# Group-norm prologue: all per-group column-sum reductions on the scalar engine

A Trainium2 kernel in raw Bass, reviewed for correctness before it was run.

## The reference

~~~python
import numpy as np
import jax
import jax.numpy as jnp
def _softmax(x, axis=-1):
    return jax.nn.softmax(x, axis=axis)
def _gelu(x):
    return jax.nn.gelu(x, approximate=True)
def _silu(x):
    return jax.nn.silu(x)
def _sigmoid(x):
    return jax.nn.sigmoid(x)
def _layernorm(x, axis=-1, eps=1e-5):
    m = jnp.mean(x, axis=axis, keepdims=True)
    v = jnp.var(x, axis=axis, keepdims=True)
    return (x - m) / jnp.sqrt(v + eps)
def _scatter_add(tgt, idx, src, axis=0):
    return tgt.at[idx].add(src)
def _segment_sum(src, seg, n):
    return jax.ops.segment_sum(src, seg, n)
kernel_name = 'mk_conv_preact_d2_conv_nchw32_e1a23c'
def setup_inputs(seed: int = 0):
    np.random.seed(seed)
    _w = jnp.asarray
    def _rec_inputs():
        import jax
        import jax.numpy as jnp
        _gk = jax.random.key(seed)
        x = -7.109e-05 + 0.9999 * jax.random.normal(jax.random.fold_in(_gk, 1), (8, 32, 512, 512), jnp.float32)
        return x
    x = _rec_inputs()
    def _L0_conv_setup():
        import jax, jax.numpy as jnp
        import numpy as np
        from jax import lax
        MAXV = 127.0
        def _quantize_per_tensor(t):
            s = jnp.max(jnp.abs(t))
            q = jnp.clip(jnp.round(t * (MAXV / s)), -MAXV, MAXV)
            return (q, s)
        key = jax.random.key(seed)
        k1, k2, k3 = jax.random.split(key, 3)
        x = jax.random.normal(k1, (8, 32, 512, 512), dtype=jnp.float32)
        weight = jax.random.normal(k2, (32, 32, 3, 3), dtype=jnp.float32) * 0.06
        bias = jax.random.normal(k3, (32,), dtype=jnp.float32) * 0.05
        return {'x': x, 'weight': weight, 'bias': bias}
    _L0_conv_all = _L0_conv_setup()
    _L0_conv_in = {k: v for k, v in _L0_conv_all.items() if k in ('weight', 'bias', )}
    del _L0_conv_all
    def _L1_conv_setup():
        import jax, jax.numpy as jnp
        import numpy as np
        B, DV, NX, NY = (8, 32, 256, 256)
        KX, KY = (16, 16)
        key = jax.random.key(seed)
        k1, k2, k3 = jax.random.split(key, 3)
        x = jax.random.normal(k1, (B, DV, NX, NY), dtype=jnp.float32)
        R_real = jax.random.uniform(k2, (DV, DV, 2 * KX, KY), dtype=jnp.float32)
        R_imag = jax.random.uniform(k3, (DV, DV, 2 * KX, KY), dtype=jnp.float32)
        return {'x': x, 'R_real': R_real, 'R_imag': R_imag}
    _L1_conv_all = _L1_conv_setup()
    _L1_conv_in = {k: v for k, v in _L1_conv_all.items() if k in ('R_real', 'R_imag', )}
    del _L1_conv_all
    return {
        "x": x,
        "L0_conv_weight": _L0_conv_in["weight"],
        "L0_conv_bias": _L0_conv_in["bias"],
        "L1_conv_R_real": _L1_conv_in["R_real"],
        "L1_conv_R_imag": _L1_conv_in["R_imag"],
    }
def reference(x, L0_conv_weight, L0_conv_bias, L1_conv_R_real, L1_conv_R_imag):
    import jax
    import jax.numpy as jnp
    def _L0_conv_ref(x, weight, bias):
        import jax, jax.numpy as jnp
        import numpy as np
        from jax import lax
        MAXV = 127.0
        def _quantize_per_tensor(t):
            s = jnp.max(jnp.abs(t))
            q = jnp.clip(jnp.round(t * (MAXV / s)), -MAXV, MAXV)
            return (q, s)
        qx, sx = _quantize_per_tensor(x)
        qw, sw = _quantize_per_tensor(weight)
        out = lax.conv_general_dilated(qx, qw, window_strides=(1, 1), padding=((1, 1), (1, 1)), dimension_numbers=('NCHW', 'OIHW', 'NCHW'))
        out = out * (sx * sw / (MAXV * MAXV))
        return out + bias.reshape(1, -1, 1, 1)
    def _L1_conv_ref(x, R_real, R_imag):
        import jax, jax.numpy as jnp
        import numpy as np
        B, DV, NX, NY = (8, 32, 256, 256)
        KX, KY = (16, 16)
        nX, nY = (x.shape[-2], x.shape[-1])
        kX = R_real.shape[2] // 2
        kY = R_real.shape[3]
        xf = jnp.fft.rfft2(x, norm='ortho')
        ix = jnp.concatenate([jnp.arange(kX), nX - kX + jnp.arange(kX)])
        xc = xf[:, :, ix, :kY]
        R = jax.lax.complex(R_real, R_imag)
        y = jnp.einsum('ijab,ejab->eiab', R, xc)
        out_f = jnp.zeros_like(xf).at[:, :, ix, :kY].set(y)
        return jnp.fft.irfft2(out_f, s=(nX, nY), norm='ortho')
    def _gn(v, G=16, eps=1e-5):
        B_, C_, H_, W_ = v.shape
        g = v.reshape(B_, G, C_ // G, H_, W_)
        m = jnp.mean(g, axis=(2, 3, 4), keepdims=True)
        s = jnp.var(g, axis=(2, 3, 4), keepdims=True)
        return ((g - m) / jnp.sqrt(s + eps)).reshape(v.shape)
    def _ln_c(v, eps=1e-6):
        m = jnp.mean(v, axis=1, keepdims=True)
        s = jnp.var(v, axis=1, keepdims=True)
        return (v - m) / jnp.sqrt(s + eps)
    def _ln_t(v, eps=1e-5):
        m = jnp.mean(v, axis=-1, keepdims=True)
        s = jnp.var(v, axis=-1, keepdims=True)
        return (v - m) / jnp.sqrt(s + eps)
    def _to_tokens(v):
        B_, C_, H_, W_ = v.shape
        return v.reshape(B_, C_, H_ * W_).transpose(0, 2, 1)
    def _from_tokens(t, like):
        B_, C_, H_, W_ = like.shape
        return t.transpose(0, 2, 1).reshape(B_, C_, H_, W_)
    x = x + _L0_conv_ref(_gn(x), L0_conv_weight, L0_conv_bias)
    x = x + _L1_conv_ref(_gn(x), L1_conv_R_real, L1_conv_R_imag)
    return x
_drawn_inputs = setup_inputs
def setup_inputs(seed=0):
    import zlib
    import numpy as np
    out = dict(_drawn_inputs(seed))
    spreads = {}
    factors = {}
    for name, (base, spread) in spreads.items():
        noise = np.random.default_rng([zlib.crc32(name.encode()), seed]).standard_normal(out[name].shape)
        drawn = base * np.exp(spread * noise) if base else spread * noise
        out[name] = jnp.asarray(drawn.astype(out[name].dtype))
    for name, factor in factors.items():
        out[name] = (out[name] * factor).astype(out[name].dtype)
    return out
~~~

## The kernel before

This version passed the check below.

Parts that the change does not touch are left out, as marked.

~~~python
import numpy as np
import concourse.bass as bass
from concourse import mybir
from contextlib import ExitStack
F32 = mybir.dt.float32
BF16 = mybir.dt.bfloat16
I16 = mybir.dt.int16
ALU = mybir.AluOpType
ACT = mybir.ActivationFunctionType
AXX = mybir.AxisListType.X
ds = bass.ds
C = 32
HW = 512
GC = 2
NG = C // GC
KM = 16
NJ = 4
MAGIC = 12582912.0
QMAX = 127.0
EPS = 1e-5
WP = HW + 4
NS = KM + 1
NK = 2 * NS
def build(nc, x, wt, bias, rt, eh, ew, gj, ei, ident, mean, gsel, bsel, comb, gsum, gbc, pavg, negm, out):
    B = x.shape[0]
    NT = B * NG
    GT = B * C
    FT = GC * HW * HW // 128
    NCH = HW // 16
    T = B * NCH
    SL = 8
    XS = 9
    TB = NCH
    HF = 2 * HW
    FC = NJ * HW
    x1 = nc.dram_tensor("x1_scratch", [B, C, HW, HW], F32, kind="Internal").ap()
# ... lines 37 to 42 left out
    with ctx:
        def sb(name, shape, dt=F32):
            return ctx.enter_context(nc.sbuf_tensor(name, shape, dt))
        def sem(name):
            return ctx.enter_context(nc.semaphore(name))
# ... lines 48 to 63 left out
        negm_s = sb("negm_s", [128, C])
        part = sb("part", [128, NT])
        comb_s = sb("comb_s", [128, 128])
        gsum_s = sb("gsum_s", [128, 128])
# ... lines 68 to 70 left out
        stat = sb("stat", [128, 4 * NT])
        ssq = sb("ssq", [128, 2 * TB])
        wst = sb("wst", [128, 2 * 3 * C])
        wq = sb("wq", [128, 2 * 3 * C], BF16)
        qedge = sb("qedge", [128, WP], BF16)
        bcol = sb("bcol", [128, 1])
        btab = sb("btab", [128, 2])
        brow = sb("brow", [1, C])
        dc = sb("dc", [128, 2])
        st4 = sb("st4", [128, 4])
        ssum = sb("ssum", [128, 1])
        sc = sb("sc", [128, 40])
        qtab = sb("qtab", [128, 4 * B])
        rhs_t = sb("rhs_t", [NT, 2 * B])
        ps = [ctx.enter_context(nc.psum_tensor(f"ps{k}", [128, 2048], F32)) for k in range(2)]
        def bank(k, p=128):
            return ps[k // 4][0:p, (k % 4) * 512:(k % 4 + 1) * 512]
        junk_a = area[:, 0:HW]
        sqs = area[:, FT:3 * FT].rearrange("p (s f) -> p s f", s=2)
        gj_stage = area[:, 3 * FT:3 * FT + NJ * 3 * 128]
        qn = 16 * WP // 2
        q = area[:, 0:qn].bitcast(BF16).rearrange("p (g w) -> p g w", g=16)
        qs = area[:, qn:2 * qn].bitcast(BF16).rearrange("p (g w) -> p g w", g=16)
        u = area[:, 2 * qn:2 * qn + FC].bitcast(I16).rearrange("p (s f) -> p s f", s=2)
        xt = area[:, 2 * qn + FC:2 * qn + 3 * FC].rearrange("p (s v f) -> p s v f", s=2, v=4)
        junk_q = area[:, 2 * qn + 3 * FC:2 * qn + 3 * FC + FC // 2].bitcast(BF16)
        def rows_bank(b, n):
            return bank(5) if b == B - 1 and n % 2 else bank(7)
        vt = mixb[:].rearrange("p (g c k) -> p g c k", g=8, c=C)
        vrows = vbuf[:].rearrange("p (t c) -> p c t", c=C)
        dky = dbuf[:].rearrange("p (c y) -> p y c", c=C)
        tmix = area[0:2 * KM, 0:GT * 64]
        r_s = ring[:, 4 * FC:8 * FC].rearrange("p (m i) -> p m i", i=C)
        def xslot(k):
            return ring[:, k * FC:(k + 1) * FC]
        NGS = 7
        def gslot(k):
            return ring[:, k * FT:(k + 1) * FT] if k < 4 else (vbuf, mixb, x2)[k - 4][:, 0:FT]
        x2v = x2[:, 0:KM * KM * 2 * B].rearrange("p (m c) -> p m c", c=2 * B)
        z12 = x2[:, 0:HW].bitcast(BF16).rearrange("p (s w) -> p s w", s=2)
        z13 = x2[:, HW:2 * HW].bitcast(BF16).rearrange("p (s w) -> p s w", s=2)
        z23 = x2[:, 2 * HW:4 * HW].rearrange("p (s w) -> p s w", s=2)
        x2o = x2[:, 0:KM * KM * 2 * B].rearrange("p (k y v b) -> p b y k v", k=KM, y=KM, v=2)
        def eslot(k):
            return xslot(k)
        def mixv(n, half, ri):
            return bank(2 * (n % 2) + half)[:, 0:32 * B].rearrange("p (y r b) -> p r b y", y=KM, r=2)[:, ri]
        ymix_v = ymix.rearrange("p (s h o b r y) -> p s h o b r y", s=2, h=2, o=2, b=B, r=2)
        def turnv(o):
            return ps[1][:, 1024 * o:1024 * o + B // 4 * 128].rearrange("p (s g i) -> p s i g", s=B // 4, g=4)
        def tmixv(n, half, o, k):
            x0 = 16 * half + 4 * n
            return tmix.rearrange("p (s k i o x) -> p o k s i x", k=4, i=C, o=2, s=B // 4)[:, o, k, :, :, x0:x0 + 4]
        s_const = sem("constants_landed")
        s_rl = sem("r_landed")
        s_g_in = [sem(f"group_landed{k}") for k in range(NGS)]
        s_cols = sem("group_column_sums_done")
        s_asum = sem("act_sum_done")
        s_dsum = sem("dve_sum_done")
        s_mean = sem("group_mean_done")
        s_nmean = sem("negmean_copied")
        s_sq = sem("squares_done")
        s_max = sem("largest_square_done")
        s_ones = sem("ones_done")
        s_dch = sem("dve_chain")
        s_f1p = sem("f1_pe")
        s_f1d = sem("f1_dve")
        s_f1a = sem("f1_act")
        s_wst0 = sem("weights_cleared")
        s_wl = sem("weights_landed")
        s_x_in = [sem(f"chunk_landed{k}") for k in range(XS)]
        s_x_out = [sem(f"chunk_stored{k}") for k in range(XS)]
        s_u = sem("scaled_done")
        s_r = sem("rounded_done")
        s_q = sem("quantised_done")
        s_qt = sem("quantise_tables_ready")
        s_ua = sem("scaled_first_half")
        s_conv = sem("conv_half_done")
        s_ev = sem("x1_half_done")
        s_ss = sem("x1_squares_done")
        s_t = sem("x1_transposed")
        s_te = sem("x1_transposed_copied")
        s_w = sem("w_transform_done")
        s_ve = sem("w_transform_copied")
        s_vt = sem("w_transform_turned")
        s_vte = sem("w_transform_turned_copied")
        s_hs = sem("h_transform_done")
        s_dd = sem("h_transform_copied")
        s_x0 = sem("dc_spectrum_done")
        s_dc = sem("dc_and_square_sums_ready")
        s_st = sem("group_sums_spread")
        s_vr = sem("x1_variance_ready")
        s_rt = sem("x1_root_ready")
        s_x2 = sem("spectrum_done")
        s_x2e = sem("spectrum_scaled")
        s_bz = sem("bias_in_z")
        s_mx = sem("mixed")
        s_mev = sem("mixed_copied_vector")
        s_mea = sem("mixed_copied_scalar")
        s_mt = sem("mixed_transposed")
        s_mtv = sem("mixed_transposed_copied_vector")
        s_mta = sem("mixed_transposed_copied_scalar")
        s_e_in = [sem(f"x1_landed{k}") for k in range(SL)]
        s_e_out = [sem(f"out_stored{k}") for k in range(SL)]
        s_tz = sem("z_weights_done")
        s_z = sem("z_done")
        s_z1 = sem("z1_done")
        s_z1c = sem("z1_copied")
        s_z23 = sem("z23_done")
        s_z2 = sem("z2_done")
        s_z3 = sem("z3_done")
        s_o = sem("inverse_done")
        s_add = sem("out_done")
        NCONST = 13
        block = ctx.enter_context(nc.Block())
        @block.sync
        def _(sp):
# ... lines 188 to 202 left out
            for t in range(XS):
                if t < 8 and t % 2 == 0:
                    sp.wait_ge(s_sq, max(n for n in range(NT) if n % NGS == t // 2) + 1)
                load(t)
# ... lines 207 to 212 left out
                sp.wait_ge(s_x_out[k], len(range(k, T, XS)) * 64)
            last = max(t for t in range(T) if 4 <= t % XS < 8)
            sp.wait_ge(s_t, 2 * (last + 1))
            sp.wait_ge(s_ss, last + 1)
            sp.dma_start(ring[:, 4 * FC:8 * FC], rt).then_inc(s_rl, 16)
            for k in (0, 1, 2, 3, 8):
                sp.wait_ge(s_x_out[k], len(range(k, T, XS)) * 64)
            sp.wait_ge(s_t, 2 * T)
            sp.wait_ge(s_ss, T)
            for k in range(SL):
                if k == 4:
                    sp.wait_ge(s_mx, 4)
                sp.dma_start(eslot(k), x1_chan[k]).then_inc(s_e_in[k], 16)
            with sp.Fori(1, GT // SL) as i:
                for k in range(SL):
                    sp.wait_ge(s_e_out[k], i * 16)
                    sp.dma_start(eslot(k), x1_chan[ds(i * SL + k, 1)].rearrange("o p f -> (o p) f")).then_inc(
                        s_e_in[k], 16)
            for k in range(SL):
                sp.wait_ge(s_e_out[k], (GT // SL) * 16)
        @block.gpsimd
        def _(pool):
            nc.gpsimd.memset(wst[:], 0.0).then_inc(s_wst0, 1)
            pool.wait_ge(s_wst0, 1)
            wm = wst[:].rearrange("p (a v m) -> p a v m", a=2, v=3)
            for a in range(2):
                for kh in range(3):
                    pool.dma_start(wm[32 * (kh + a):32 * (kh + a) + 32, a], wt[:, kh]).then_inc(s_wl, 16)
            for r in range(4):
                pool.dma_start(bcol[32 * r:32 * r + 32, :], bias).then_inc(s_wl, 16)
            pool.dma_start(brow[:], bias.rearrange("c o -> o c")).then_inc(s_wl, 16)
            for t in range(T):
                b, m = divmod(t, TB)
                pool.wait_ge(s_ev, 2 * t + 2)
                for r in range(4):
                    pool.dma_start(x1_rows[b, m, r],
                                   xslot(t % XS)[32 * r:32 * r + 32, :].rearrange("p (g w) -> p g w", g=4)
                                   ).then_inc(s_x_out[t % XS], 16)
        NWL = (6 + 4 + 1) * 16
        def col(k, p=128):
            return sc[0:p, k:k + 1]
        def st(n, c):
            return stat[:, ds(c + n * NT, 1)] if not isinstance(c, int) else stat[:, n * NT + c:n * NT + c + 1]
        @block.scalar
        def _(act):
            def group_sum(n):
                act.wait_ge(s_cols, n + 1)
                act.activation(junk_a, bank(n % 4), ACT.Identity, accum_out=part[:, n:n + 1]).then_inc(s_asum, 1)
            def squares(n):
                act.wait_ge(s_mean, n + 1)
                act.activation(st(1, n), bank(4 + n % 4)[:, 0:1], ACT.Copy).then_inc(s_nmean, 1)
                act.wait_ge(s_nmean, n + 1)
                if n >= 2:
                    act.wait_ge(s_max, n - 1)
                act.activation(sqs[:, n % 2], gslot(n % NGS), ACT.Square, bias=st(1, n),
                               accum_out=st(2, n)).then_inc(s_sq, 1)
            group_sum(0)
            for n in range(NT):
                if n % 2 and n + 1 < NT:
                    group_sum(n + 1)
                squares(n)
            act.wait_ge(s_f1d, 1)
            act.activation(sc[0:NT, 7:9], sc[0:NT, 5:7], ACT.Sqrt).then_inc(s_f1a, 1)
            def scaled(t):
                b = t // TB
                act.wait_ge(s_x_in[t % XS], (t // XS + 1) * 64)
                if t >= 2:
                    act.wait_ge(s_r, t - 1)
                act.activation(u[:, t % 2, 0:HF], xslot(t % XS)[:, 0:HF], ACT.Identity,
                               bias=qtab[:, 2 * B + b:2 * B + b + 1],
                               scale=qtab[:, B + b:B + b + 1]).then_inc(s_ua, 1)
            def turned(t, pair):
                act.wait_ge(s_t, 2 * t + pair + 1)
                if t >= 2 and pair == 0:
                    act.wait_ge(s_w, t - 1)
                for k in range(2):
                    if pair:
                        last = act.activation(xt[:, t % 2, 2 + k], bank(4 + k), ACT.Copy)
                        continue
                    last = act.activation(
                        xt[:, t % 2, 2 * pair:2 * pair + 2].rearrange("p v (g k m) -> p k (v g) m", g=4, k=2)[:, k],
                        bank(4 + k).rearrange("p (s m) -> p s m", m=64), ACT.Copy)
                last.then_inc(s_te, 1)
            def squared(t):
                b, m = divmod(t, TB)
                act.wait_ge(s_ev, 2 * t + 2)
                if t >= 2 * TB and m == 0:
                    act.wait_ge(s_dc, b - 1)
                act.activation(junk_q, xslot(t % XS), ACT.Square, bias=qtab[:, 3 * B + b:3 * B + b + 1],
                               accum_out=ssq[:, (b % 2) * TB + m:(b % 2) * TB + m + 1]).then_inc(s_ss, 1)
            def w_copied(t):
                b, m = divmod(t, TB)
                act.wait_ge(s_w, t + 1)
                if b and m == 3:
                    act.wait_ge(s_vt, 8 * b)
                act.activation(vbuf[:, (m - 3) * 128:(m + 1) * 128], bank(6), ACT.Copy).then_inc(s_ve, 1)
            def rows_copied(b, n):
                act.wait_ge(s_vt, 8 * b + n + 1)
                act.activation(vt[:, :, 4 * n:4 * n + 4, :],
                               rows_bank(b, n).rearrange("p (c g k) -> p g c k", c=4, g=8), ACT.Copy).then_inc(s_vte, 1)
            def h_copied(b):
                act.wait_ge(s_hs, b + 1)
                if b:
                    act.wait_ge(s_x2, b)
                act.activation(dbuf[:], bank(7), ACT.Copy).then_inc(s_dd, 1)
            def root(b):
                act.wait_ge(s_vr, b + 1)
                act.activation(col(7), col(5), ACT.Sqrt).then_inc(s_rt, 1)
            act.wait_ge(s_qt, 1)
            scaled(0)
            for i in range(T + 20):
                b, j = divmod(i - (TB + 5), TB)
                small = i >= TB + 5
                if i + 1 < T:
                    scaled(i + 1)
                if 6 <= i and i - 6 < T and (i - 6) % 4 == 3:
                    w_copied(i - 6)
                if small and j == 6:
                    h_copied(b)
                if small and 1 <= j < 5:
                    rows_copied(b, 2 * j - 1)
                if 4 <= i and i - 4 < T:
                    turned(i - 4, 0)
                    squared(i - 4)
                if small and j < 4:
                    rows_copied(b, 2 * j)
                if 4 <= i and i - 4 < T:
                    turned(i - 4, 1)
                if small and j == 12:
                    root(b)
            def mixed_copy(n):
# ... lines 344 to 346 left out
                yv = ymix_v[:, n % 2, 1]
                act.activation(yv[:, 0, :, 0], mixv(n, 1, 0), ACT.Copy)
                act.activation(yv[:, 0, :, 1], mixv(n, 1, 1), ACT.Copy)
                act.activation(yv[:, 1, :, 0], mixv(n, 1, 1), ACT.Copy)
                act.activation(yv[:, 1, :, 1], mixv(n, 1, 0), ACT.Copy, scale=-1.0).then_inc(s_mea, 1)
            def turned_copy(n, half, o):
                act.wait_ge(s_mt, 4 * n + 2 * half + o + 1)
                act.activation(tmixv(n, half, o, 2), turnv(o)[64:96], ACT.Copy)
                act.activation(tmixv(n, half, o, 3), turnv(o)[96:128], ACT.Copy).then_inc(s_mta, 1)
            mixed_copy(0)
            for n in range(4):
                if n < 3:
                    mixed_copy(n + 1)
                for half in range(2):
                    for o in range(2):
                        turned_copy(n, half, o)
            def z_weights(k, t):
                for o in (0, 64):
                    last = act.activation(yz[0:2 * KM, 128 * (k % 2) + o:128 * (k % 2) + o + 64],
                                          tmix[:, ds(t * 64, 64)], ACT.Copy)
                last.then_inc(s_tz, 1)
            def z_first(k, t):
                act.wait_ge(s_z, t + 1)
                act.activation(z12[:, k % 2], bank(4 + k % 2), ACT.Copy).then_inc(s_z1, 1)
                act.wait_ge(s_z1, t + 1)
                act.activation(z13[0:64, k % 2], z12[0:64, k % 2], ACT.Copy).then_inc(s_z1c, 1)
            def e_store(k, t):
                act.wait_ge(s_add, t * 2 + 2)
                act.dma_start(out_chan[ds(t, 1)].rearrange("o p f -> (o p) f"), eslot(k)).then_inc(s_e_out[k], 16)
            act.wait_ge(s_bz, 1)
            z_weights(0, 0)
            z_weights(1, 1)
            for k in range(SL):
                z_first(k, k)
                if k >= 2:
                    e_store(k - 2, k - 2)
                z_weights(k, k + 2)
            with act.Fori(1, GT // SL - 1) as i:
                for k in range(SL):
                    z_first(k, i * SL + k)
                    e_store((k - 2) % SL, i * SL + (k - 2))
                    z_weights(k, i * SL + (k + 2))
            for k in range(SL):
                t = GT - SL + k
                z_first(k, t)
                e_store((k - 2) % SL, t - 2)
                if t + 2 < GT:
                    z_weights(k, t + 2)
            e_store(6, GT - 2)
            e_store(7, GT - 1)
        @block.vector
        def _(dve):
            chain = [0]
            def link(ins):
                chain[0] += 1
                ins.then_inc(s_dch, 1)
                dve.wait_ge(s_dch, chain[0])
            link(nc.vector.memset(ones_s[:], 1.0))
            def group_sum(n):
                dve.wait_ge(s_cols, n + 1)
                nc.vector.tensor_reduce(part[:, n:n + 1], bank(n % 4), AXX, ALU.add).then_inc(s_dsum, 1)
            def largest(n):
                dve.wait_ge(s_sq, n + 1)
                nc.vector.tensor_reduce(st(3, n), sqs[:, n % 2], AXX, ALU.max).then_inc(s_max, 1)
            dve.wait_ge(s_const, 16 * NCONST)
            link(nc.vector.tensor_copy(gj_s[:], gj_stage))
            for n in range(NT):
                if n:
                    largest(n - 1)
                if n % 2 == 0:
                    group_sum(n + 1)
            largest(NT - 1)
            def newton(n, w):
                v, r, t, y = (sc[0:n, c:c + w] for c in (5, 7, 9, 11))
                link(nc.vector.reciprocal(t, r))
                link(nc.vector.tensor_tensor(y, v, t, ALU.mult))
                link(nc.vector.tensor_tensor(y, y, r, ALU.add))
                link(nc.vector.tensor_scalar(y, y, 0.5, None, ALU.mult))
                link(nc.vector.reciprocal(col(13, n), col(11, n)))
            dve.wait_ge(s_f1p, 1)
            nm, sq, mxs = (bank(0, NT)[:, 128 * n:128 * n + 128] for n in range(3))
            link(nc.vector.tensor_copy(col(1, NT), nm[:, 0:1]))
            link(nc.vector.tensor_reduce(col(2, NT), sq, AXX, ALU.add))
            link(nc.vector.tensor_scalar(col(5, NT), col(2, NT), 1.0 / (128 * FT), EPS, ALU.mult, ALU.add))
            link(nc.vector.tensor_reduce(col(3, NT), mxs, AXX, ALU.max))
            nc.vector.tensor_scalar(col(6, NT), col(3, NT), 1.0e-34, None, ALU.max).then_inc(s_f1d, 1)
            dve.wait_ge(s_f1a, 1)
            newton(NT, 2)
            nc.vector.tensor_tensor(col(15, NT), col(12, NT), col(13, NT), ALU.mult).then_inc(s_f1d, 1)
            dve.wait_ge(s_wl, NWL)
            nc.vector.tensor_reduce(col(16), wst[:], AXX, ALU.max, apply_absolute_value=True).then_inc(s_f1d, 1)
            dve.wait_ge(s_f1p, 2)
            link(nc.vector.tensor_reduce(col(17, 1), bank(1, 1)[:, 0:NT], AXX, ALU.max))
            link(nc.vector.tensor_reduce(col(18, 1), bank(1, 1)[:, 128:256], AXX, ALU.max))
            link(nc.vector.reciprocal(sc[0:1, 20:22], sc[0:1, 17:19]))
            link(nc.vector.tensor_scalar(sc[0:1, 20:22], sc[0:1, 20:22], QMAX, None, ALU.mult))
            link(nc.vector.tensor_tensor(col(22, 1), col(17, 1), col(18, 1), ALU.mult))
            nc.vector.tensor_scalar(col(22, 1), col(22, 1), 1.0 / (QMAX * QMAX), None, ALU.mult).then_inc(s_f1d, 1)
            dve.wait_ge(s_f1p, 3)
            link(nc.vector.tensor_copy(sc[:, 24:27], bank(2)[:, 0:3]))
            link(nc.vector.tensor_tensor(col(27, NT), col(13, NT), col(24, NT), ALU.mult))
            nc.vector.tensor_scalar(rhs_t[:, 0:B], bsel_s[:], col(1, NT), None, ALU.mult)
            nc.vector.tensor_scalar(rhs_t[:, B:2 * B], bsel_s[:], col(27, NT), None, ALU.mult).then_inc(s_f1d, 1)
            link(nc.vector.tensor_scalar(wst[:], wst[:], col(25), None, ALU.mult))
            link(nc.vector.tensor_scalar(wq[:], wst[:], MAGIC, MAGIC, ALU.add, ALU.subtract))
            link(nc.vector.memset(btab[:], 0.0))
            nc.vector.tensor_scalar(btab[0:32, 0:1], bcol[0:32, :], float(HW), None, ALU.mult)
            nc.vector.tensor_scalar(btab[32:64, 1:2], bcol[32:64, :], float(HW), None, ALU.mult)
            link(nc.vector.tensor_scalar(brow[:], brow[:], float(HW), None, ALU.mult))
            dve.wait_ge(s_f1p, 4)
            link(nc.vector.tensor_copy(qtab[:, 0:2 * B], bank(3)[:, 0:2 * B]))
            link(nc.vector.tensor_tensor(qtab[:, 2 * B:3 * B], qtab[:, 0:B], qtab[:, B:2 * B], ALU.mult))
            link(nc.vector.tensor_scalar(qtab[:, 3 * B:4 * B], qtab[:, 0:B], bcol[:, 0:1], None, ALU.add))
            dve.wait_ge(s_sq, NT)
            nc.vector.memset(q[:, :, 0:2], 0.0)
            nc.vector.memset(q[:, :, 2 + HW:WP], 0.0)
            nc.vector.memset(qs[:, :, 0:2], 0.0)
            nc.vector.memset(qs[:, :, 2 + HW:WP], 0.0)
            nc.vector.memset(qedge[:], 0.0).then_inc(s_qt, 1)
            dve.wait_ge(s_qt, 1)
            def quantise(t):
                b, m = divmod(t, TB)
                g0 = 4 * (t % 4)
                dve.wait_ge(s_x_in[t % XS], (t // XS + 1) * 64)
                nc.vector.tensor_scalar(u[:, t % 2, HF:2 * HF], xslot(t % XS)[:, HF:2 * HF], qtab[:, b:b + 1],
                                        qtab[:, B + b:B + b + 1], ALU.add, ALU.mult).then_inc(s_u, 1)
                dve.wait_ge(s_u, t + 1)
                dve.wait_ge(s_ua, t + 1)
                nc.vector.tensor_copy(q[:, g0:g0 + 4, 2:2 + HW],
                                      u[:, t % 2].rearrange("p (g w) -> p g w", g=4)).then_inc(s_r, 1)
# ... lines 477 to 483 left out
                if g0 == 0:
                    nc.vector.tensor_copy(qs[64:128, 0:3, :], q[0:64, 1:4, :]).then_inc(s_q, 1)
                else:
                    nc.vector.tensor_copy(qs[64:128, g0 - 1:g0 + 3, :], q[0:64, g0:g0 + 4, :]).then_inc(s_q, 1)
            def combine(t, h):
                dve.wait_ge(s_conv, 2 * t + h + 1)
                half = xslot(t % XS)[:, h * HF:(h + 1) * HF]
                nc.vector.scalar_tensor_tensor(out=half, in0=ps[0][:, h * HF:(h + 1) * HF], scalar=col(26), in1=half,
                                               op0=ALU.mult, op1=ALU.add).then_inc(s_ev, 1)
            def sums(b):
                dve.wait_ge(s_x0, b + 1)
                dve.wait_ge(s_ss, (b + 1) * TB)
                nc.vector.tensor_reduce(ssum[:], ssq[:, (b % 2) * TB:(b % 2) * TB + TB], AXX, ALU.add)
                nc.vector.tensor_tensor(dc[:], bank(7)[:, 0:2], btab[:], ALU.add).then_inc(s_dc, 1)
            def variance(b):
                dve.wait_ge(s_st, b + 1)
                link(nc.vector.tensor_copy(st4[:], bank(7)[:, 0:4]))
                link(nc.vector.tensor_tensor(col(31), st4[:, 1:2], qtab[:, b:b + 1], ALU.add))
                link(nc.vector.tensor_tensor(col(32), col(31), col(31), ALU.mult))
                link(nc.vector.tensor_scalar(col(33), st4[:, 0:1], 1.0 / (GC * HW * HW), EPS, ALU.mult, ALU.add))
                nc.vector.tensor_tensor(col(5), col(33), col(32), ALU.subtract).then_inc(s_vr, 1)
            def spectrum(b):
# ... lines 506 to 513 left out
            for i in range(T + 20):
                b, j = divmod(i - (TB + 5), TB)
                small = i >= TB + 5
                if 3 <= i and i - 3 < T:
                    combine(i - 3, 0)
                    combine(i - 3, 1)
                if i < T:
                    quantise(i)
                if i == T:
                    nc.vector.memset(qs[64:128, 15, :], 0.0).then_inc(s_q, 1)
                if small and j == 8:
                    sums(b)
                if small and j == 11:
                    variance(b)
                if small and j == 14:
                    spectrum(b)
            def mixed_copy(n):
# ... lines 531 to 538 left out
            def turned_copy(n, half, o):
                dve.wait_ge(s_mt, 4 * n + 2 * half + o + 1)
                nc.vector.tensor_copy(tmixv(n, half, o, 0), turnv(o)[0:32])
                nc.vector.tensor_copy(tmixv(n, half, o, 1), turnv(o)[32:64]).then_inc(s_mtv, 1)
            mixed_copy(0)
            for n in range(4):
                if n < 3:
                    mixed_copy(n + 1)
                for half in range(2):
                    for o in range(2):
                        turned_copy(n, half, o)
            dve.wait_ge(s_mta, 16)
            dve.wait_ge(s_mtv, 16)
            zdc = tmix.rearrange("p (b c x) -> p x b c", b=B, c=C)[0:1, 0]
            nc.vector.tensor_tensor(zdc, zdc, brow[:].rearrange("p (o c) -> p o c", o=1).broadcast_to([1, B, C]),
                                    ALU.add).then_inc(s_bz, 1)
            def z_rest(k, t):
                dve.wait_ge(s_z1, t + 1)
                nc.vector.tensor_tensor(z23[64:128, k % 2], bank(4 + k % 2)[64:128, :], z12[64:128, k % 2],
                                        ALU.subtract).then_inc(s_z23, 1)
                dve.wait_ge(s_z23, t + 1)
                nc.vector.tensor_copy(z12[64:128, k % 2], z23[64:128, k % 2]).then_inc(s_z2, 1)
                dve.wait_ge(s_z2, t + 1)
                nc.vector.tensor_tensor(z13[64:128, k % 2], z23[64:128, k % 2], z12[64:128, k % 2],
                                        ALU.subtract).then_inc(s_z3, 1)
            def add(k, landed, t):
                dve.wait_ge(s_e_in[k], landed)
                for hj in range(2):
                    dve.wait_ge(s_o, t * 2 + (hj + 1))
                    half = eslot(k)[:, hj * 2 * HW:(hj + 1) * 2 * HW]
                    nc.vector.tensor_tensor(half, ps[0][:, hj * 2 * HW:(hj + 1) * 2 * HW], half,
                                            ALU.add).then_inc(s_add, 1)
            for k in range(SL):
                z_rest(k, k)
                if k:
                    add(k - 1, 16, k - 1)
            with dve.Fori(1, GT // SL) as i:
                for k in range(SL):
                    z_rest(k, i * SL + k)
                    add((k - 1) % SL, i * 16 + (16 if k else 0), i * SL + (k - 1))
            add(SL - 1, GT // SL * 16, GT - 1)
        @block.tensor
        def _(pe):
            mm = nc.tensor.matmul
            pe.wait_ge(s_const, 16 * NCONST)
            def column_sums(n):
                pe.wait_ge(s_g_in[n % NGS], (n // NGS + 1) * 32)
                if n >= 4:
                    pe.wait_ge(s_mean, n - 3)
                for j in range(8):
                    g = j % 4
                    last = mm(bank(n % 4)[32 * g:32 * g + 32, :], negm_s[:], gslot(n % NGS)[:, j * HW:(j + 1) * HW],
                              start=(j < 4), stop=(j >= 4))
                last.then_inc(s_cols, 1)
            column_sums(0)
            for n in range(NT):
                if n + 1 < NT:
                    column_sums(n + 1)
                pe.wait_ge(s_dsum if n % 2 else s_asum, n // 2 + 1)
                if n >= 4:
                    pe.wait_ge(s_nmean, n - 3)
                mm(bank(4 + n % 4)[:, 0:1], mean_s[:], part[:, n:n + 1], start=True, stop=True).then_inc(s_mean, 1)
            pe.wait_ge(s_sq, NT)
            pe.wait_ge(s_max, NT)
            for n in range(3):
                last = nc.tensor.transpose(bank(0, NT)[:, 128 * n:128 * n + 128],
                                           stat[:, (n + 1) * NT:(n + 2) * NT], id_s[:])
            last.then_inc(s_f1p, 1)
            pe.wait_ge(s_f1d, 3)
            nc.tensor.transpose(bank(1, 1)[:, 0:NT], col(15, NT), id_s[0:NT, 0:NT])
            nc.tensor.transpose(bank(1, 1)[:, 128:256], col(16), id_s[:]).then_inc(s_f1p, 1)
            pe.wait_ge(s_f1d, 4)
            mm(bank(2)[:, 0:3], ones_s[:], sc[0:1, 20:23], start=True, stop=True).then_inc(s_f1p, 1)
            pe.wait_ge(s_f1d, 5)
            mm(bank(3)[:, 0:2 * B], gsel_s[:], rhs_t[:], start=True, stop=True).then_inc(s_f1p, 1)
            def conv(t, h):
                if h == 0:
                    pe.wait_ge(s_q, t + 2)
                if t:
                    pe.wait_ge(s_ev, 2 * (t - 1) + h + 1)
                for g in (2 * h, 2 * h + 1):
                    n = 4 * (t % 4) + g
                    above = qs[:, n - 1] if n else (qs[:, 15] if t % TB else qedge)
                    for dw in range(3):
                        for cg, a, src in ((1, 0, q[:, n]), (2, 1, q[:, n]), (3, 0, qs[:, n]), (0, 1, above)):
                            last = mm(ps[0][32 * cg:32 * cg + 32, HW * g:HW * g + HW],
                                      wq[:, (3 * a + dw) * C:(3 * a + dw + 1) * C], src[:, 1 + dw:1 + dw + HW],
                                      start=(dw == 0), stop=(dw == 2))
                last.then_inc(s_conv, 1)
            def turn_x1(t, v):
                if v == 0:
                    pe.wait_ge(s_ev, 2 * t + 2)
                if t or v:
                    pe.wait_ge(s_te, 2 * t + v // 2)
                for g in range(4):
                    if v >= 2:
                        last = nc.tensor.transpose(bank(4 + v % 2)[:, 128 * g:128 * g + 128],
                                                   xslot(t % XS)[:, g * HW + 128 * v:g * HW + 128 * v + 128], id_s[:])
                        continue
                    for k in range(2):
                        c0 = 256 * (v % 2) + 64 * g
                        last = nc.tensor.transpose(bank(4 + k)[:, c0:c0 + 64],
                                                   xslot(t % XS)[64 * k:64 * k + 64,
                                                                 g * HW + 128 * v:g * HW + 128 * v + 128],
                                                   id_s[64 * k:64 * k + 64, 64 * k:64 * k + 64])
                if v % 2:
                    last.then_inc(s_t, 1)
            def along_w1(t):
                pe.wait_ge(s_te, 2 * t + 2)
                if t >= 4 and t % 4 == 0:
                    pe.wait_ge(s_ve, t // 4)
                for v in range(4):
                    for g in range(4):
                        last = mm(ps[1][32 * g:32 * g + 32, 1024 + 128 * (t % 4):1024 + 128 * (t % 4) + 128],
                                  ew_s[:, 32 * v:32 * v + 32], xt[:, t % 2, v, 128 * g:128 * g + 128],
                                  start=(v == 0), stop=(v == 3))
                last.then_inc(s_w, 1)
            def turn_rows(b, n):
# ... lines 657 to 662 left out
                elif n == 1:
                    pe.wait_ge(s_te, 2 * T)
                else:
                    pe.wait_ge(s_vte, 8 * b + n - 1)
                for c in range(4):
# ... lines 668 to 693 left out
            for i in range(T + 20):
                b, j = divmod(i - (TB + 5), TB)
                small = i >= TB + 5
                if 4 <= i and i - 4 < T:
                    turn_x1(i - 4, 0)
                    turn_x1(i - 4, 1)
                if 2 <= i and i - 2 < T:
                    conv(i - 2, 0)
                if small and j < 4:
                    turn_rows(b, 2 * j)
                if 4 <= i and i - 4 < T:
                    turn_x1(i - 4, 2)
                    turn_x1(i - 4, 3)
                if 2 <= i and i - 2 < T:
                    conv(i - 2, 1)
                if 5 <= i and i - 5 < T:
                    along_w1(i - 5)
                if small and j < 4:
                    turn_rows(b, 2 * j + 1)
                if small and j == 4:
                    along_h1(b)
                if small and j == 7:
                    dc_first(b)
                if small and j == 9:
                    spread(b)
                if small and j == 12:
                    spectra(b)
            def mix(n):
# ... lines 722 to 825 left out
def kernel(x, L0_conv_weight, L0_conv_bias, L1_conv_R_real, L1_conv_R_imag):
# ... lines 827 to 829 left out
    B = x.shape[0]
    R = np.stack([np.asarray(L1_conv_R_real), np.asarray(L1_conv_R_imag)])
    R = np.stack([R[:, :, :, :KM], R[:, :, :, :KM - 1:-1]])
    R = R.transpose(0, 1, 3, 4, 5, 2).reshape(128, KM * KM * C)
# ... lines 834 to 836 left out
    for name, a in arrays.items():
        feed[f"in_{name}"] = np.ascontiguousarray(a)
        aps[name] = nc.dram_tensor(f"in_{name}", list(a.shape), F32, kind="ExternalInput").ap()
    out = nc.dram_tensor("out", list(x.shape), F32, kind="ExternalOutput").ap()
# ... lines 841 to 844 left out
~~~

## The change

The first group norm needs a sum for each of the NT = 128 groups. TensorE folds a group into one PSUM bank, a second engine reduces that bank into one column of `part`, and TensorE turns the column into the negated mean. Previously the scalar engine reduced even groups and the vector engine reduced odd ones. This version gives every reduction to the scalar engine through `accum_out`, one group ahead of the squares. The vector engine keeps only the largest-square reduction, and the two-way semaphore choice on TensorE becomes a single count.

~~~diff
--- before.py
+++ after.py
@@ -125,9 +125,8 @@
         s_rl = sem("r_landed")
         s_g_in = [sem(f"group_landed{k}") for k in range(NGS)]
         s_cols = sem("group_column_sums_done")
         s_asum = sem("act_sum_done")
-        s_dsum = sem("dve_sum_done")
         s_mean = sem("group_mean_done")
         s_nmean = sem("negmean_copied")
         s_sq = sem("squares_done")
         s_max = sem("largest_square_done")
@@ -267,9 +266,9 @@
                 act.activation(sqs[:, n % 2], gslot(n % NGS), ACT.Square, bias=st(1, n),
                                accum_out=st(2, n)).then_inc(s_sq, 1)
             group_sum(0)
             for n in range(NT):
-                if n % 2 and n + 1 < NT:
+                if n + 1 < NT:
                     group_sum(n + 1)
                 squares(n)
             act.wait_ge(s_f1d, 1)
             act.activation(sc[0:NT, 7:9], sc[0:NT, 5:7], ACT.Sqrt).then_inc(s_f1a, 1)
@@ -401,22 +400,15 @@
                 chain[0] += 1
                 ins.then_inc(s_dch, 1)
                 dve.wait_ge(s_dch, chain[0])
             link(nc.vector.memset(ones_s[:], 1.0))
-            def group_sum(n):
-                dve.wait_ge(s_cols, n + 1)
-                nc.vector.tensor_reduce(part[:, n:n + 1], bank(n % 4), AXX, ALU.add).then_inc(s_dsum, 1)
             def largest(n):
                 dve.wait_ge(s_sq, n + 1)
                 nc.vector.tensor_reduce(st(3, n), sqs[:, n % 2], AXX, ALU.max).then_inc(s_max, 1)
             dve.wait_ge(s_const, 16 * NCONST)
             link(nc.vector.tensor_copy(gj_s[:], gj_stage))
             for n in range(NT):
-                if n:
-                    largest(n - 1)
-                if n % 2 == 0:
-                    group_sum(n + 1)
-            largest(NT - 1)
+                largest(n)
             def newton(n, w):
                 v, r, t, y = (sc[0:n, c:c + w] for c in (5, 7, 9, 11))
                 link(nc.vector.reciprocal(t, r))
                 link(nc.vector.tensor_tensor(y, v, t, ALU.mult))
@@ -593,9 +585,9 @@
             column_sums(0)
             for n in range(NT):
                 if n + 1 < NT:
                     column_sums(n + 1)
-                pe.wait_ge(s_dsum if n % 2 else s_asum, n // 2 + 1)
+                pe.wait_ge(s_asum, n + 1)
                 if n >= 4:
                     pe.wait_ge(s_nmean, n - 3)
                 mm(bank(4 + n % 4)[:, 0:1], mean_s[:], part[:, n:n + 1], start=True, stop=True).then_inc(s_mean, 1)
             pe.wait_ge(s_sq, NT)
~~~

## The check

The check is the build for the chip, then a run in the instruction-level simulator with its race detector on. The run must end, and the outputs must be finite and agree with the reference within bounds. The ways it can end:

A. it passes
B. a data race: two accesses to the same memory (SBUF, PSUM or DRAM) that nothing orders, a PSUM bank conflict among them
C. a semaphore race: a wait that different increments can meet, or an increment or clear that is not ordered with a wait and can change what the wait sees
D. deadlock or hang: instructions wait on each other for ever, whether the build finds the cycle, the simulator stops, or the run times out
E. NaN or inf turns up in an output or on the way
F. wrong values: finite, but they differ from the reference by more than the check allows
G. a read of memory that was never written or still holds another tile's data, or an access out of bounds
H. the build refuses the kernel: no space, an operand or instruction that the hardware rules do not allow, or a check of the builder such as low-precision accumulation
I. the chip stops the program with an error

## The review, before the run

**`junk_a`, least trusted.** Every `group_sum` dumps its elementwise output into the same `area[:, 0:HW]`.
- Before, two ACT dumps always had a full round trip between them: `s_asum`, the mean matmul, `s_mean`, `squares`.
- Now `group_sum(0)` is followed directly by `group_sum(1)`. The only wait between them is `act.wait_ge(s_cols, 2)`. TensorE reaches that count without looking at `s_asum`, because `column_sums(n + 1)` comes before `pe.wait_ge(s_asum, n + 1)`. No semaphore orders this one write-after-write pair.
- From `group_sum(1)` on, the order is explicit. `squares(n)` issues the Copy into `st(1, n)` after `group_sum(n+1)`, then waits for it with `act.wait_ge(s_nmean, n + 1)`, before `group_sum(n+2)`.
- The uncovered pair is two writes by one in-order engine to bytes nobody reads. The Trainium skill (VectorE page) reports same-engine read-after-write as the measured hazard, and the ScalarE queue is strict FIFO. No value depends on the dump. A detector that demands a semaphore even for same-engine output dependences would report it.

**`junk_a` against later users.** `q` overlays it. The vector engine clears the pads of `q` after `dve.wait_ge(s_sq, NT)`. `squares(127)` waited for `s_mean` 128, which follows `s_asum` 128, so the last dump is finished. `sqs` starts at FT = 4096, clear of 0..511.

**`s_asum` counts.** There is one increment per group, 128 in all, in ACT program order. TensorE waits for `n + 1` for n = 0..127. One engine raising a count twice without a round trip is already in the passing code: `combine(t, 0)` and `combine(t, 1)` on `s_ev`.

**`part`.** Column n is written only by `group_sum(n)`. It is read by the mean matmul after `s_asum` reaches n + 1.

**PSUM banks 0 to 3.** `column_sums(n)` refills bank n % 4 after `pe.wait_ge(s_mean, n - 3)`. The mean of group n−4 followed its `s_asum`, so ACT's read is over. While ACT reads bank n % 4, TensorE writes bank (n+1) % 4. The later transposes and small matmuls in banks 0 to 3 follow `s_sq` NT, which now covers the odd groups too.

**PSUM banks 4 to 7.** The mean of group n waits for `s_nmean` n − 3, so ACT's Copy of group n−4 is done. This is unchanged.

**Deadlock.** At trip n, ACT needs `s_cols` = n + 2 and then `s_mean` = n + 1.
- TensorE issues `column_sums(n+1)` first. It needs the load of group n+1 and, from group 4 on, the mean of group n−3.
- With seven slots, that load reuses the slot of group n−6, whose squares ACT has already issued.
- TensorE then needs `s_asum` = n + 1, which ACT raised one trip earlier. At n = 4, `s_nmean` 1 came from `squares(0)`.
- `squares(n)` also needs `s_max` n − 1, which is `largest(n-2)`, and that needs `s_sq` n − 1. No cycle closes.

**Vector engine.** `largest(0)` to `largest(127)` are the same 128 reductions in the same order, so `s_max` ends at 128. `sqs` is still protected by `s_max` on ACT. Nothing later on the vector engine relied on its old `s_cols` waits; its next PSUM read follows `s_f1p`.

**Names and build.** `s_dsum` disappears from its definition, its increment and its wait. No other use shows in the printed code. The omitted sync lines issue loads, where the visible pattern is `s_sq`. The ACT instruction already ran for even groups with the same shapes, so no new operand form appears.

**Numerics and initialisation.** Odd groups now get the same fp32 accumulation over 512 column sums that even groups passed with. Every `part` column is written before its read.

Chances: A 0.70, B 0.21, C 0.02, D 0.02, E 0.01, F 0.01, G 0.01, H 0.01, I 0.01.

Forecast: A.

## The result

The version failed with a data race.

~~~text
RaceCondition: Single-core race (core 0)
WRITE(area) without proper synchronization with prior op WRITE(area) which is Activation instruction #1, but this WRITE is only synchronized with Activation instructions through #0.
Prior Instruction I-3613 : ACT Activation wait:S[group_column_sums_done]>=1 out=[dt.float32@area_set:[[16384, 128], [1, 512]], dt.float32@part_set:[[128, 128], [1, 1]]] in=[dt.float32@ps0_set:[[2048, 128], [1, 512]], 0, 1, 0] func=ActivationFunctionType.Identity  update:S[act_sum_done]++1
Current Instruction I-3615 : ACT Activation wait:S[group_column_sums_done]>=2 out=[dt.float32@area_set:[[16384, 128], [1, 512]], dt.float32@part_set+1:[[128, 128], [1, 1]]] in=[dt.float32@ps0_set+512:[[2048, 128], [1, 512]], 0, 1, 0] func=ActivationFunctionType.Identity  update:S[act_sum_done]++1
~~~

## The repair

A later version passed the same check. Against the failing version:

~~~diff
--- before.py
+++ after.py
@@ -79,19 +79,19 @@
         dc = sb("dc", [128, 2])
         st4 = sb("st4", [128, 4])
         ssum = sb("ssum", [128, 1])
         sc = sb("sc", [128, 40])
         qtab = sb("qtab", [128, 4 * B])
         rhs_t = sb("rhs_t", [NT, 2 * B])
         ps = [ctx.enter_context(nc.psum_tensor(f"ps{k}", [128, 2048], F32)) for k in range(2)]
         def bank(k, p=128):
             return ps[k // 4][0:p, (k % 4) * 512:(k % 4 + 1) * 512]
-        junk_a = area[:, 0:HW]
+        junk_a = area[:, 0:2 * HW].rearrange("p (s f) -> p s f", s=2)
         sqs = area[:, FT:3 * FT].rearrange("p (s f) -> p s f", s=2)
         gj_stage = area[:, 3 * FT:3 * FT + NJ * 3 * 128]
         qn = 16 * WP // 2
         q = area[:, 0:qn].bitcast(BF16).rearrange("p (g w) -> p g w", g=16)
         qs = area[:, qn:2 * qn].bitcast(BF16).rearrange("p (g w) -> p g w", g=16)
         u = area[:, 2 * qn:2 * qn + FC].bitcast(I16).rearrange("p (s f) -> p s f", s=2)
         xt = area[:, 2 * qn + FC:2 * qn + 3 * FC].rearrange("p (s v f) -> p s v f", s=2, v=4)
         junk_q = area[:, 2 * qn + 3 * FC:2 * qn + 3 * FC + FC // 2].bitcast(BF16)
         def rows_bank(b, n):
@@ -250,19 +250,19 @@
         NWL = (6 + 4 + 1) * 16
         def col(k, p=128):
             return sc[0:p, k:k + 1]
         def st(n, c):
             return stat[:, ds(c + n * NT, 1)] if not isinstance(c, int) else stat[:, n * NT + c:n * NT + c + 1]
         @block.scalar
         def _(act):
             def group_sum(n):
                 act.wait_ge(s_cols, n + 1)
-                act.activation(junk_a, bank(n % 4), ACT.Identity, accum_out=part[:, n:n + 1]).then_inc(s_asum, 1)
+                act.activation(junk_a[:, n % 2], bank(n % 4), ACT.Identity, accum_out=part[:, n:n + 1]).then_inc(s_asum, 1)
             def squares(n):
                 act.wait_ge(s_mean, n + 1)
                 act.activation(st(1, n), bank(4 + n % 4)[:, 0:1], ACT.Copy).then_inc(s_nmean, 1)
                 act.wait_ge(s_nmean, n + 1)
                 if n >= 2:
                     act.wait_ge(s_max, n - 1)
                 act.activation(sqs[:, n % 2], gslot(n % NGS), ACT.Square, bias=st(1, n),
                                accum_out=st(2, n)).then_inc(s_sq, 1)
             group_sum(0)
~~~

## Which parts matter

Each of these was run through the same check:

- only the part of the repair at lines 88 to 88 (from `junk_a = area[:, 0:HW]`) of the failing version: was refused by the build ("AssertionError: activation free size mismatch: AP[0] has 1024 elements per partition, AP[1] has 512 elements per partition /   line 833, in kernel: build(nc, **aps, out=out) /   line 255, in build: @block.scalar")
- only the part of the repair at lines 259 to 259 (from `act.activation(junk_a, bank(n % 4), ACT.Identity, accum_out=part[:, n:`) of the failing version: was refused by the build ("AssertionError: activation free size mismatch: AP[0] has 1 elements per partition, AP[1] has 512 elements per partition /   line 833, in kernel: build(nc, **aps, out=out) /   line 255, in build: @block.scalar")

## Why

**The fault.** Every `group_sum` sends its elementwise output, which nobody needs, to one scratch range, `junk_a = area[:, 0:HW]`. The change dropped the parity test, so ACT now runs `if n + 1 < NT: group_sum(n + 1)` on every trip. ACT's program order therefore begins `group_sum(0)`, `group_sum(1)`, `squares(0)`.

The two operations in the message can be counted out. I-3613 waits for `S[group_column_sums_done]>=1` and writes column 0 of `part`, so it is `group_sum(0)`. I-3615 waits for `>=2`, reads `ps0_set+512` (bank 1) and writes `part_set+1`, so it is `group_sum(1)`. Both write `area_set:[[16384, 128], [1, 512]]`.

**What stands between them.** The only wait is `act.wait_ge(s_cols, n + 1)` with n = 1. `s_cols` reaches 2 from `column_sums(1)`. TensorE issues that before its first `pe.wait_ge(s_asum, n + 1)`, so the count says nothing about `group_sum(0)` having finished. That fits the message: the second write is synchronized with Activation instructions only through #0, and the first write is #1.

**Why the earlier version passed.** ACT then reduced only the even groups. Between `group_sum(0)` and `group_sum(2)` stood `squares(0)`. It waits for `s_mean` ≥ 1, and TensorE raises that only after `s_asum` ≥ 1. Removing the parity test moved the next dump ahead of that round trip.

**Later pairs.** `group_sum(n+2)` follows `squares(n)`. The wait for `s_mean` ≥ n + 1 there covers only groups 0 to n, not the dump of group n+1. Another wait, `act.wait_ge(s_nmean, n + 1)`, is on a Copy that ACT issues after `group_sum(n+1)`. The run stopped at the first pair, so it does not show whether the detector accepts that as covering the dump.

**The repair.** Two lines do the work and need each other.
- `junk_a = area[:, 0:2 * HW].rearrange("p (s f) -> p s f", s=2)` makes two slots of 512 elements.
- `junk_a[:, n % 2]` alternates between them.

Each line alone was refused by the build for a size mismatch: 1024 against 512 elements for the definition alone, 1 against 512 for the use alone. Those refusals concern shapes and say nothing about the race.

Together they remove the overlap. `group_sum(0)` and `group_sum(1)` now write different bytes. A slot is next written by `group_sum(n+2)`, after `squares(n)` has waited for `s_mean` ≥ n + 1, which follows `s_asum` ≥ n + 1 and so the end of `group_sum(n)`. Every reuse then rests on an explicit chain ACT → TensorE → ACT, without the `s_nmean` argument. This cures the reported conflict rather than hiding it, and `group_sum` stays one group ahead.

The wider scratch is free. It ends at element 1024, `sqs` starts at FT = 4096, and the pads of `q`, which overlay it, are cleared after `dve.wait_ge(s_sq, NT)`.

**Not involved.** The removal of `s_dsum`, the single count in `pe.wait_ge(s_asum, n + 1)` and the shorter `largest` loop stay in the passing version. The columns of `part` and the PSUM banks of the two operations are distinct.

A wait on `s_asum` ≥ n at the head of `group_sum(n)` should also order the dumps, at the cost of a stall (not run).

## On a chip

No harm to the result is to be expected, so here only the checker objects. This rests on the code, in which no printed line reads the `junk_a` dump and the pads of `q` over it are cleared only after `s_sq` reaches NT. The Trainium skill's PSUM page also calls the ScalarE queue strict FIFO; no chip run is shown.

## The review in hindsight

The review found the exact pair and the cause, then chose another letter. It wrote "No semaphore orders this one write-after-write pair" and gave the reason, that TensorE reaches `s_cols` 2 without looking at `s_asum`. It even said a detector demanding a semaphore for same-engine output dependences "would report it", yet gave B only 0.21.

What went wrong is the weight put on "The uncovered pair is two writes by one in-order engine to bytes nobody reads." That is true, but it weighs the effect on values, while the check includes a race detector that compares accesses. The forecast leaned, without a line of code to close the question, on queue order on one engine counting as ordering.

The code gave a hint before any run. In its printed lines, the passing version kept a round trip between any two successive ACT dumps to one range. For `junk_a` the review described it itself. For `junk_q`, `squared(t)` is followed by `turned(t, 1)`, whose `s_te` TensorE awaits in `turn_x1(t + 1, 0)` before it raises the `s_t` that ACT awaits ahead of `squared(t + 1)`. So nothing in the printed code had shown that back-to-back dumps to one range would be accepted.

The checks of `s_asum` counts, `part`, the PSUM banks and the deadlock chain agree with the repaired version, which keeps them unchanged and passes.

## What to carry to other kernels

When work moves from two engines to one, or an operation is issued one step earlier, list every buffer it writes, discarded elementwise outputs beside an `accum_out` included, and find the wait that orders each write after the previous one. Program order on one engine did not satisfy this race detector, even for bytes that nobody reads. If the wait concerns only the input, as `s_cols` does here, alternate two scratch slots and check that the reuse two steps later lies behind a completed round trip.
